# A change to a kernel

A Trainium2 kernel in raw Bass. Each change is traced through the code before it is run; then its result is given, and at the end why.

## The inputs

The reference program's inputs, by name, type and shape:

~~~text
x: float32 [12500, 96]
src: int32 [412500]
dst: int32 [412500]
edge_attr_4: float32 [412500, 4]
edge_weight1: float32 [412500, 1]
L0_gnn_W_l0: float32 [1, 96]
L0_gnn_b_l0: float32 [96]
L0_gnn_W_l1: float32 [96, 96]
L0_gnn_b_l1: float32 [96]
L0_gnn_W00: float32 [96, 96]
L0_gnn_b00: float32 [96]
L0_gnn_W01: float32 [96, 96]
L0_gnn_b01: float32 [96]
L0_gnn_W10: float32 [96, 96]
L0_gnn_b10: float32 [96]
L0_gnn_W11: float32 [96, 96]
L0_gnn_b11: float32 [96]
L1_gnn_W_node: float32 [96, 96]
L1_gnn_b_node: float32 [96]
L1_gnn_g_node: float32 [96]
L1_gnn_beta_node: float32 [96]
L1_gnn_W_edge: float32 [4, 96]
L1_gnn_b_edge: float32 [96]
L1_gnn_g_edge: float32 [96]
L1_gnn_beta_edge: float32 [96]
L1_gnn_W_msg: float32 [288, 96]
L1_gnn_b_msg: float32 [96]
L1_gnn_g_msg: float32 [96]
L1_gnn_beta_msg: float32 [96]
~~~

## The kernel

This version passes the check below. Parts that the changes do not touch are left out, as marked.

~~~python
from contextlib import ExitStack
import concourse.bass as bass
from concourse import mybir
F32 = mybir.dt.float32
BF16 = mybir.dt.bfloat16
I32 = mybir.dt.int32
ALU = mybir.AluOpType
ACT = mybir.ActivationFunctionType
AX_X = mybir.AxisListType.X
P = 128
T = 26
W = 112
R = 32
# ... lines 14 to 29 stand in the diff
    return CHUNKS[first][0], sum(CHUNKS[last])
def need(eng, sem, count):
    if not isinstance(count, int) or count > 0:
        eng.wait_ge(sem, count)
def opening(k):
    return isinstance(k, int) and k == 0
def repeat(eng, n, body):
# ... lines 37 to 40 left out
def phases(eng, iters, start, body):
    body(0, 0)
    for lo, hi, late in ((1, start, 0), (start, min(start + 1, iters), 1), (start + 1, iters, 2)):
        if lo < hi:
            with eng.Fori(lo, hi) as k:
                body(k, late)
class Marks:
    def __init__(self, sem, *names):
        self.sem, self.names = sem, names
    def of(self, ins):
        ins.then_inc(self.sem, 1)
# ... lines 52 to 63 stand in the diff
        for q in range(width):
            beside(k, late, q)
            for lag, stage in plan:
                if q >= lag:
                    stage(k, q - lag)
                elif not opening(k):
# ... lines 70 to 77 stand in the diff
                stage(iters - 1, width + q - lag)
def chunk(q):
    t0, nt = CHUNKS[q % NC_]
    return q // NC_, q % NC_, t0, nt
def gnn_kernel(nc, a, out):
    NPAD, C = a["x_rows"].shape
    N = a["nodes"]
    E = a["edges"]
    S = slabs_of(E)
    ITERS = S // U
    STEP = NODE_TILES * P
    STEPS = NPAD // STEP
    TILES = NPAD // P
    EPAD = S * T * P
    C1 = C + 1
    D = a["ea_nat"].shape[0]
    KW = a["w_hid0"].shape[0]
# ... lines 95 to 101 stand in the diff
    with ctx:
        def sb(name, shape, dt=F32, where=ctx):
            return where.enter_context(nc.sbuf_tensor(name, shape, dt))
        stage = [0]
        def pools(where, **banks):
            stage[0] += 1
            return {n: [where.enter_context(nc.psum_tensor(f"ps{stage[0]}_{n}{i}", [P, 512], F32)) for i in range(k)]
# ... lines 109 to 118 stand in the diff
        base_i = sb("base_i", [1, S], I32)
        base_all = sb("base_all", [P, S])
        fits = sb("fits", [1, 1], I32)
        ident = sb("ident", [P, P])
        node_row = sb("node_row", [P, P])
        first = sb("first", [P, TILES])
# ... lines 125 to 129 left out
        w_hid1 = sb("w_hid1", [KE + 1, C + R], BF16)
        w_e0 = sb("w_e0", [C1, C])
# ... lines 132 to 152 left out
        q_rows = nc.dram_tensor("q_rows", (NPAD, C), F32, kind="Internal").ap()
        w_parts = nc.dram_tensor("w_parts", (4, EPAD), BF16, kind="Internal").ap()
        ea_parts = nc.dram_tensor("ea_parts", (3 * D + 1, EPAD), BF16, kind="Internal").ap()
        nf_rows = nc.dram_tensor("nf_rows", (NPAD, C), F32, kind="Internal").ap()
        w_hid0_rows = nc.dram_tensor("w_hid0_rows", (KW, C), BF16, kind="Internal").ap()
        near = nc.dram_tensor("near", (S, T * P), BF16, kind="Internal").ap()
        def chain(eng, sem):
            count = [0]
            def go(ins):
                count[0] += 1
                ins.then_inc(sem, 1)
                return count[0]
            def done():
                eng.wait_ge(sem, count[0])
# ... lines 167 to 174 left out
        with ExitStack() as st:
# ... lines 176 to 185 left out
            due = sb("due", [1, S], F32, st)
# ... lines 187 to 197 left out
            block = st.enter_context(nc.Block())
            @block.sync
            def _(sp):
# ... lines 201 to 212 left out
            def _(act):
                act.dma_start(w_parts[3:4, :], a["is_edge"]).then_inc(s["ones"], 16)
                act.dma_start(ea_parts[3 * D:3 * D + 1, :], a["is_edge"]).then_inc(s["ones"], 16)
                act.wait_ge(s["ones"], 32)
            @block.tensor
            def _(pe):
# ... lines 219 to 223 left out
            def _(v):
# ... lines 225 to 256 left out
                v.wait_ge(s["near"], 16)
# ... lines 258 to 262 left out
                v.tensor_copy(near_b[:], near_f[:]).then_inc(s["near"], 16)
# ... lines 264 to 276 left out
        def edge_pass(name, table, y=None, split_edges=False, stats=False, last=False):
            K = KE + 1 if last else KW
            HC = C + R if last else C
            M = C1 if last else C
            with ExitStack() as st:
# ... lines 282 to 288 stand in the diff
                part0 = [sb(f"{name}_part0_{i}", [P, CH * C1], BF16, st) for i in range(NC_)]
                part1 = [sb(f"{name}_part1_{i}", [P, CH * C1], BF16, st) for i in range(2)]
                part2 = [sb(f"{name}_part2_{i}", [P, CH * C1], BF16, st) for i in range(2)]
                hot = [sb(f"{name}_hot{i}", [P, CH * P], BF16, st) for i in range(2)]
# ... lines 293 to 299 stand in the diff
                    tot = sb("tot", [P, 2 * C], F32, st)
                    mom = sb("mom", [P, 2 * C], F32, st)
                    var = sb("var", [P, C], F32, st)
# ... lines 303 to 309 stand in the diff
                    xs = sb("xs", [P, NODE_TILES * C], F32, st)
                    xt = sb("xt", [C1, STEP], F32, st)
                    parts_y = sb("parts_y", [P, NODE_TILES * 6], F32, st)
                    mv_y = sb("mv_y", [P, NODE_TILES * 2], F32, st)
                    rstd = sb("rstd", [P, NODE_TILES], F32, st)
                    shift = sb("shift", [P, NODE_TILES], F32, st)
                    nf = sb("nf", [P, NODE_TILES * C], F32, st)
# ... lines 317 to 322 left out
                if split_edges:
# ... lines 324 to 331 left out
                    hid_p = [sb(f"hid_p{i}", [KE, C], BF16, st) for i in range(3)]
                    hid_t = sb("hid_t", [KE, C], F32, st)
                    tail_f = sb("tail_f", [KE + 1, R], F32, st)
                    hid_loads = [(hid_f[0], a["w_hid0"]), (hid_f[1], a["w_hid1"]), (pick[0], a["pick0"]),
                                 (pick[1], a["pick1"]), (tail_f, a["tail"])]
                ps = pools(st, hid=2, pre=2, win=2, **(dict(feat=1, node=1) if stats else dict(f=1, tot=1) if last else dict(node=1)))
                s = Sems(st, name)
# ... lines 339 to 370 stand in the diff
                    act.wait_ge(s["hid"], n + 1)
                    need(act, s["pre"], free)
                    act.activation(hid[b][0:C, 0:nt * P], ps["hid"][b][0:C, 0:nt * P], ACT.Relu).then_inc(s["rhid"], 1)
                def relu_features(act, q, b, n, free):
                    nt = CHUNKS[q % NC_][1]
                    act.wait_ge(s["f"], n + 1)
                    need(act, s["bn"], free)
                    act.activation(feat[b][:, 0:nt * P], ps["feat"][0][0:C, 0:nt * P], ACT.Relu).then_inc(s["rf"], 1)
                def tiles_of(x, nt, stride):
                    return x[:].rearrange("p (t c) -> p t c", c=stride)[:, 0:nt, 0:C]
                def relu_message(act, j, q, b, n, free, part_free):
                    t0, nt = CHUNKS[q % NC_]
                    m3 = got[j][:, t0 * C:(t0 + nt) * C].rearrange("p (t c) -> p t c", c=C)
                    act.wait_ge(s["add"], n + 1)
# ... lines 385 to 387 left out
                    act.activation(tiles_of(part0[q % NC_], nt, C1), m3, ACT.Relu).then_inc(s["part0"], 1)
                def subtract_first(v, q, b, n, free):
                    nt = CHUNKS[q % NC_][1]
                    v.wait_ge(s["part0"], n + 1)
# ... lines 392 to 394 left out
                def second_part(act, q, b, n, free):
# ... lines 396 to 398 left out
                    act.copy(tiles_of(part1[b], nt, C1), tiles_of(rem[b], nt, C)).then_inc(s["part1"], 1)
                def third_part(v, q, b, n, free):
                    nt = CHUNKS[q % NC_][1]
                    v.wait_ge(s["part1"], n + 1)
                    need(v, s["seg"], free)
                    v.tensor_tensor(tiles_of(part2[b], nt, C1), tiles_of(rem[b], nt, C), tiles_of(part1[b], nt, C1),
                                    ALU.subtract).then_inc(s["part2"], 1)
                def sum_window(pe, bank, hot_b, width, parts, t, start, stop):
                    for i, part in enumerate(parts):
                        mm = pe.matmul(bank[0:M, 0:width], part[:, t * C1:t * C1 + M], hot_b[:, t * width:(t + 1) * width],
                                       start=start and i == 0, stop=stop and i == 2)
                    return mm
# ... lines 411 to 415 left out
                def batch_statistics(v, slab, q, b, n):
# ... lines 417 to 421 left out
                    v.bn_stats(parts[:, c * 6:(c + 1) * 6], feat[b][:, 0:nt * P]).then_inc(s["bn"], 1)
                    if c == NC_ - 1:
# ... lines 424 to 426 left out
                        v.bn_aggr(mv1[:], parts[:]).then_inc(s["flush"], 1)
                        v.wait_ge(s["flush"], slab + 1)
                        v.tensor_copy(slab_mv[:, bass.ds(slab * 2, 2)], mv1[:]).then_inc(s["keep"], 1)
                def add_gathered(v, j, q, b, n, inc=True):
                    t0, nt = CHUNKS[q % NC_]
                    v.wait_ge(s["pre"], n + 1)
                    at = got[j][:, t0 * C:(t0 + nt) * C]
                    ins = v.tensor_tensor(at, at, ps["pre"][b][:, 0:nt * C], ALU.add)
                    return ins.then_inc(s["add"], 1) if inc else ins
                def add_squares(v, q, b, n):
# ... lines 437 to 439 left out
                    v.tensor_tensor(sumsq[:, 0:nt * C], sumsq[:, 0:nt * C], sq[b][:, 0:nt * C], ALU.add).then_inc(s["sumsq"], 1)
                def prepare(v):
# ... lines 442 to 451 left out
                        go(v.memset(none[:], -3e38))
                        go(v.memset(zeros[:], 0.0))
                        for x in acc:
                            go(v.memset(x[:], 0.0))
                        done()
# ... lines 457 to 464 stand in the diff
                        v.wait_ge(s["wf"], 16)
                        split(go, done, v, w_f[:], [x[:] for x in w_p])
                        go(v.memset(w_hid1[:], 0.0))
                        go(v.memset(sums[C:C1, :], 0.0))
                        v.wait_ge(s["hf"], 16 * len(hid_loads))
                        for x, m, to in ((hid_f[0], pick[0], w_hid0[:]), (hid_f[1], pick[1], w_hid1[0:KE, 0:C])):
                            K = x.shape[0]
# ... lines 472 to 483 left out
                    v.sem_inc(s["step"], 1)
# ... lines 485 to 504 left out
                def norm_nodes(v):
# ... lines 506 to 518 left out
                    v.wait_ge(s["root"], 1)
                    go(v.reciprocal(var[:], var[:]))
                    done()
                    go(v.tensor_tensor(node_g[:], var[:], gb_node[:, 0:C], ALU.mult))
                    done()
                    go(v.tensor_tensor(var[:], mom[:, 0:C], node_g[:], ALU.mult))
# ... lines 525 to 531 stand in the diff
                on_dve = Marks(s["n_dve"], *(("rows",) if split_edges else ("scaled", "added") if last else
                                             ("y", "stat0", "stat1", "aggr0", "aggr1", "recip", "shift", "x0", "x1",
                                              "nf0", "nf1", "acc0", "acc1")))
                def node_cols(i):
                    return bass.ds(i * STEP, STEP)
                def node_y(i):
                    return y[:, bass.ds(i * (NODE_TILES * C), NODE_TILES * C)]
# ... lines 539 to 541 left out
                def load_features(sp, i):
                    sp.wait_ge(s["step"], i + 1)
                    sp.nop(nofuse=True)
                    sp.dma_start(nf_in[:].rearrange("p (t c) -> p t c", c=C),
                                 nf_rows[node_cols(i), :].rearrange("(t p) c -> p t c", p=P)).then_inc(s["n_in"], 16)
                def first_layer(i):
                    nc.tensor.wait_ge(s["step"], i + 1)
# ... lines 549 to 553 left out
                def turn_cols(i):
                    on_act.wait(nc.tensor, "sums", i)
                    for t in range(NODE_TILES):
                        mm = nc.tensor.transpose(ps["node"][0][:, t * C:(t + 1) * C], cols[:, t * P:(t + 1) * P], ident[0:C, 0:C])
                    on_pe.of(mm)
                def second_rows(i):
                    on_act.wait(nc.tensor, "z", i)
                    for t in range(NODE_TILES):
                        mm = nc.tensor.matmul(ps["node"][0][:, t * C:(t + 1) * C], z[:, t * P:(t + 1) * P], w_conv[l][1][:],
                                              start=True, stop=True)
                    on_pe.of(mm)
                def turn_x2(i):
                    on_dve.wait(nc.tensor, "x1", i)
                    for t in range(NODE_TILES):
                        mm = nc.tensor.transpose(ps["node"][0][0:C, t * P:(t + 1) * P], xs[:, t * C:(t + 1) * C], ident[:])
                    on_pe.of(mm)
                def message_products(i):
                    on_act.wait(nc.tensor, "xt", i)
                    for t in range(NODE_TILES):
                        mm = nc.tensor.matmul(ps["node"][0][:, t * 2 * C:(t + 1) * 2 * C], xt[:, t * P:(t + 1) * P],
                                              w_wide[:, 0:2 * C], start=True, stop=True)
                    on_pe.of(mm)
                def node_products(i):
                    on_act.wait(nc.tensor, "pq", i)
                    for t in range(NODE_TILES):
                        mm = nc.tensor.matmul(ps["node"][0][:, t * C:(t + 1) * C], xt[:, t * P:(t + 1) * P],
                                              w_wide[:, 2 * C:3 * C], start=True, stop=True)
                    on_pe.of(mm)
                def relu_z(i):
                    on_pe.wait(nc.scalar, "a", i)
                    on_act.of(nc.scalar.activation(z[0:C, :], ps["node"][0][0:C, 0:STEP], ACT.Relu, bias=b_conv[l][0][:]))
                def clear_sums(i):
# ... lines 586 to 594 left out
                def root_y(i):
                    on_dve.wait(nc.scalar, "aggr1", i)
                    on_act.of(nc.scalar.activation(rstd[:], mv_y[:].rearrange("p (t m) -> p m t", m=2)[:, 1, :], ACT.Sqrt, bias=eps[:]))
                def copy_x2(i):
# ... lines 599 to 602 left out
                def store_pq(i):
# ... lines 604 to 610 left out
                def square_nf(i):
# ... lines 612 to 615 left out
                def copy_rows(i):
                    on_pe.wait(nc.vector, "turn", i)
                    on_dve.of(nc.vector.tensor_copy(rows_out[:], ps["node"][0][:, 0:NODE_TILES * C]))
                def residual(i):
# ... lines 620 to 631 left out
                def layer_norm(i):
# ... lines 633 to 642 left out
                def relu_nf(i):
# ... lines 644 to 648 left out
                def add_nf(i):
# ... lines 650 to 654 left out
                def end_step(i):
# ... lines 656 to 658 left out
                    v.sem_inc(s["step"], 1)
                def add_features(i):
                    v = nc.vector
                    v.wait_ge(s["n_in"], 16 * (i + 1))
                    at = nf_in[:].rearrange("p (t c) -> p t c", c=C)
                    on_dve.of(v.tensor_tensor(at, at, node_g[:].unsqueeze(1).to_broadcast([P, NODE_TILES, C]), ALU.mult))
                    on_dve.wait(v, "scaled", i)
                    on_dve.of(v.tensor_tensor(node_y(i), node_y(i), nf_in[:], ALU.add))
                    on_dve.wait(v, "added", i)
                    v.sem_inc(s["step"], 1)
                def node_stages(eng):
                    if last:
                        return [(3, add_features)] if eng is nc.vector else []
                    if split_edges:
# ... lines 673 to 681 stand in the diff
                            if lo < STEPS:
                                with eng.Fori(lo, STEPS) as i:
                                    load_features(eng, i)
                        return
                    if eng is nc.gpsimd:
                        return
                    stages = node_stages(eng)
                    if eng is nc.tensor and not last:
                        for sem, count in summed:
                            eng.wait_ge(sem, count)
                        eng.nop(nofuse=True)
                    if stages and lo < STEPS:
                        with eng.Fori(lo, STEPS) as i:
# ... lines 695 to 720 stand in the diff
                        if split_edges:
                            load_piece(sp, k)
# ... lines 723 to 728 stand in the diff
                        if split_edges:
                            store_parts(sp, k)
                    phases(sp, ITERS, START, body)
                    if split_edges:
                        sp.wait_ge(s["init"], 1)
                        sp.dma_start(w_hid0_rows, w_hid0[:]).then_inc(s["whid"], 16)
                        sp.wait_ge(s["whid"], 16)
                        sp.wait_ge(s["eout"], 48 * ITERS)
                def load_piece(sp, k):
# ... lines 738 to 740 left out
                    sp.dma_start(e_f[:].rearrange("p (d i) -> p d i", d=D),
                                 a["ea_nat"][:, :, bass.ds(k * PIECE, PIECE)].rearrange("d p i -> p d i")).then_inc(s["ef"], 16)
# ... lines 743 to 761 left out
                def gpsimd_windows(gp):
                    def body(k):
                        for j in range(U):
                            for g, (_, end) in enumerate(GROUPS):
                                if not opening(k):
                                    gp.wait_ge(s["part0"], Q * (k - 1) + NC_ * j + end + 1)
                                if g == 0:
                                    gp.wait_ge(s[f"idx{j}"], 16 * (k + 1))
                                gp.nop(nofuse=True)
                                for t in range(*group_tiles(g)):
                                    gp.indirect_dma_start(got[j][:, t * C:(t + 1) * C], None, table,
                                                          bass.IndirectOffsetOnAxis(idx[j][:, t:t + 1], 0)
                                                          ).then_inc(s[f"got{j}{g}"], 16)
                    repeat(gp, ITERS, body)
# ... lines 776 to 788 stand in the diff
                        need(pe, s["add"], left(k, q))
# ... lines 790 to 813 stand in the diff
                    plan = [(0, lambda k, q: relu_hidden(act, q, q % 2, Q * k + q, left(k, q)))]
                    if stats:
                        plan += [(0, lambda k, q: relu_features(act, q, q % 2, Q * k + q, left(k, q)))]
                    def message(k, q):
                        part_free = Q * k + q - NC_ + 1
                        relu_message(act, chunk(q)[0], q, q % 2, Q * k + q, left(k, q), part_free)
# ... lines 820 to 824 left out
                def vector_windows(v):
                    def near_rows(k, q):
                        nt = chunk(q)[3]
                        v.wait_ge(s["hid"], Q * k + q + 1)
                        need(v, s["pre"], left(k, q))
                        v.tensor_scalar(hid[q % 2][C:C + R, 0:nt * P], ps["hid"][q % 2][C:C + R, 0:nt * P],
                                        0.0, None, ALU.is_equal).then_inc(s["hot_t"], 1)
                    def add_window(k, q):
                        j, c, _, _ = chunk(q)
# ... lines 834 to 843 stand in the diff
                        v.tensor_tensor(hot[q % 2][:, 0:nt * W].rearrange("p (t w) -> p t w", w=W),
                                        node_row[:, 0:W].unsqueeze(1).to_broadcast([P, nt, W]),
                                        rel[:, bass.ds((k * U + j) * T + t0, nt)].unsqueeze(2).to_broadcast([P, nt, W]),
                                        ALU.is_equal).then_inc(s["hot"], 1)
                    def add_rows(k, q):
                        j, c, _, _ = chunk(q)
                        for g, (start, _) in enumerate(GROUPS):
                            if c == start:
                                t0, t1 = group_tiles(g)
                                v.wait_ge(s[f"got{j}{g}"], 16 * (t1 - t0) * (k + 1))
                        add_gathered(v, j, q, q % 2, Q * k + q)
# ... lines 855 to 864 stand in the diff
                             (4, add_window), (2, one_hot)]
                    if stats:
                        plan += [(0, lambda k, q: batch_statistics(v, k * U + chunk(q)[0], q, q % 2, Q * k + q))]
                    plan += [(1, add_rows)]
                    if last:
                        plan += [(2, lambda k, q: add_squares(v, q, q % 2, Q * k + q))]
# ... lines 871 to 873 left out
                def sync_general(sp):
                    if split_edges:
# ... lines 876 to 883 left out
                        sp.wait_ge(s["eout"], 48 * ITERS)
                    def body(k):
                        if not opening(k):
                            sp.wait_ge(s["slab"], k)
# ... lines 888 to 891 left out
                def gpsimd_general(gp):
                    def body(k):
# ... lines 894 to 898 left out
                        for t in range(T):
                            gp.indirect_dma_start(got[0][:, t * C:(t + 1) * C], None, table,
                                                  bass.IndirectOffsetOnAxis(idx[0][:, t:t + 1], 0)).then_inc(s["got00"], 16)
                            if last:
                                gp.indirect_dma_start(got[1][:, t * C:(t + 1) * C], None, q_rows,
                                                      bass.IndirectOffsetOnAxis(q_idx[:, t:t + 1], 0)).then_inc(s["got10"], 16)
                    repeat(gp, S, body)
                def tensor_general(pe):
                    def body(k):
                        pe.wait_ge(s["row0"], ROWS * (k + 1))
                        if stats:
                            pe.wait_ge(s["srow0"], 48 * (k + 1))
                        for c, (t0, nt) in enumerate(CHUNKS):
# ... lines 912 to 917 left out
                            for t in range(nt):
                                mm = pe.matmul(ps["pre"][0][:, t * C:(t + 1) * C], hid[0][0:C if last else C1, t * P:(t + 1) * P],
                                               (w_e1 if last else w_e0)[:], start=True, stop=True)
                            mm.then_inc(s["pre"], 1)
                            pe.wait_ge(s["part2"], n + 1)
                            pe.nop(nofuse=True)
                            with pe.Fori(0, NW) as w:
                                pe.wait_ge(s["hot"], n * NW + w + 1)
                                for t in range(nt):
                                    mm = sum_window(pe, ps["win"][0], hot[0], P, (part0[c], part1[0], part2[0]), t,
                                                    t == 0, t == nt - 1)
                                mm.then_inc(s["win1"], 1)
# ... lines 930 to 943 left out
                def vector_general(v):
                    if split_edges:
                        repeat(v, ITERS, lambda k: split_piece(v, k))
                    def body(k):
                        need(v, s["slab"], k)
                        v.tensor_scalar(dst[:], rel[:, bass.ds(k * T, T)], base_all[:, bass.ds(k, 1)], None,
                                        ALU.add).then_inc(s["dst"], 1)
# ... lines 951 to 953 left out
                        for c, (t0, nt) in enumerate(CHUNKS):
                            n = k * NC_ + c
                            if last:
                                v.wait_ge(s["hid"], n + 1)
# ... lines 958 to 960 left out
                            if c == 0:
                                v.wait_ge(s["got00"], 16 * T * (k + 1))
                            if last:
                                if c == 0:
                                    v.wait_ge(s["got10"], 16 * T * (k + 1))
                                at = got[0][:, t0 * C:(t0 + nt) * C]
                                v.tensor_tensor(at, at, got[1][:, t0 * C:(t0 + nt) * C], ALU.add).then_inc(s["qadd"], 1)
                                v.wait_ge(s["qadd"], 2 * n + 1)
                                at3 = at.rearrange("p (t c) -> p t c", c=C)
                                v.tensor_tensor(at3, at3, c_all[:].unsqueeze(1).to_broadcast([P, nt, C]), ALU.add).then_inc(s["qadd"], 1)
# ... lines 971 to 974 left out
                            with v.Fori(0, NW) as w:
# ... lines 976 to 978 left out
                                v.tensor_tensor(hot[0][:, 0:nt * P].rearrange("p (t w) -> p t w", w=P),
                                                node_row[:].unsqueeze(1).to_broadcast([P, nt, P]),
                                                off[:, 0:nt].unsqueeze(2).to_broadcast([P, nt, P]),
                                                ALU.is_equal).then_inc(s["hot"], 1)
                                v.wait_ge(s["win1"], n * NW + w + 1)
                                at = sums[0:M, bass.ds(w * P, P)]
                                v.tensor_tensor(at, at, ps["win"][0][0:M, 0:P], ALU.add).then_inc(s["win0"], 1)
                                v.wait_ge(s["win0"], n * NW + w + 1)
                            if last:
                                add_squares(v, c, 0, n)
                        v.drain().then_inc(s["slab"], 1)
                    repeat(v, S, body)
                def both(eng, windows, general):
# ... lines 992 to 998 stand in the diff
                @block.sync
                def _(sp):
                    if split_edges:
                        sp.dma_start(w_f[:], a["w_nat"].rearrange("o p i -> (o p) i")).then_inc(s["wf"], 16)
                        for to, src in hid_loads:
                            sp.dma_start(to[:], src).then_inc(s["hf"], 16)
# ... lines 1005 to 1010 left out
                    if stats:
                        sp.wait_ge(s["step"], STEPS + 1)
                        sp.dma_start(p_rows[NPAD - 1:NPAD, :], none[:]).then_inc(s["pad"], 16)
                        sp.wait_ge(s["pad"], 16)
                @block.gpsimd
                def _(gp):
                    both(gp, gpsimd_windows, gpsimd_general)
                @block.tensor
                def _(pe):
# ... lines 1020 to 1031 left out
                def _(act):
# ... lines 1033 to 1044 left out
                def _(v):
                    prepare(v)
                    both(v, vector_windows, vector_general)
        def moments(v, ready, count, sem, k, y, parts, some, mv):
            n = UN * NODE_TILES
            v.wait_ge(ready, count)
            need(v, sem, (2 * n + 1) * k)
            for t in range(n):
                v.bn_stats(parts[:, t * 6:(t + 1) * 6], y[:, bass.ds((k * n + t) * C, C)]).then_inc(sem, 1)
            v.wait_ge(sem, (2 * n + 1) * k + n)
            v.nop(nofuse=True)
            for t in range(n):
                v.bn_aggr(some[:, 2 * t:2 * t + 2], parts[:, t * 6:(t + 1) * 6]).then_inc(sem, 1)
            v.wait_ge(sem, (2 * n + 1) * k + 2 * n)
            v.tensor_copy(mv[:, bass.ds(k * n * 2, n * 2)], some[:]).then_inc(sem, 1)
        def root(act, sem, mv, rstd):
            act.activation(rstd[:], mv[:].rearrange("p (t m) -> p m t", m=2)[:, 1, :], ACT.Sqrt, bias=eps[:]).then_inc(sem, 1)
        def scales(v, go, done, sem, mv, rstd, shift):
            v.wait_ge(sem, 1)
# ... lines 1064 to 1083 left out
        def finish(y, mv):
            with ExitStack() as st:
# ... lines 1086 to 1089 left out
                parts = sb("o_parts", [P, UN * NODE_TILES * 6], F32, st)
# ... lines 1091 to 1093 left out
                block = st.enter_context(nc.Block())
                n = UN * NODE_TILES
                iters = STEPS // UN
                @block.tensor
                def _(pe):
                    def add_up(k, q):
                        pe.wait_ge(s["sum"], UN * k + q + 1)
                        need(pe, s["y"], UN * k + q - 1)
                        for t in range(NODE_TILES):
                            mm = pe.matmul(ps["y"][q % 2][:, t * C:(t + 1) * C], part[q % 2][:, t * P:(t + 1) * P], w_fin[:],
                                           start=True, stop=True)
                        mm.then_inc(s["pe"], 1)
                    for i in range(CH):
                        mm = pe.matmul(ps["sq"][0][0:C, 0:1], sumsq[:, i * C:(i + 1) * C], ones[:, 0:1],
# ... lines 1108 to 1115 left out
                def _(act):
# ... lines 1117 to 1119 left out
                    def normalize(k):
                        for t in range(1, n, 2):
                            tile = k * n + t
                            at = y[:, bass.ds(tile * C, C)]
# ... lines 1124 to 1134 left out
                def _(v):
                    def add_products(k, q):
                        v.wait_ge(s["pe"], UN * k + q + 1)
                        at = y[:, bass.ds((k * UN + q) * NODE_TILES * C, NODE_TILES * C)]
# ... lines 1139 to 1141 left out
                    def normalize(k):
                        for t in range(0, n, 2):
                            tile = k * n + t
                            at = y[:, bass.ds(tile * C, C)]
                            v.tensor_scalar(at, at, rstd[:, bass.ds(tile, 1)], shift[:, bass.ds(tile, 1)],
                                            ALU.mult, ALU.add).then_inc(s["n0"], 1)
# ... lines 1148 to 1171 left out
                def _(sp):
                    def store(k):
# ... lines 1174 to 1176 left out
                        sp.dma_start(out[bass.ds(k * n * P, n * P), :].rearrange("(t p) c -> p t c", p=P),
                                     y[:, bass.ds(k * n * C, n * C)].rearrange("p (t c) -> p t c", c=C)).then_inc(s["out"], 16)
                    repeat(sp, iters, store)
                    sp.wait_ge(s["out"], 16 * iters)
# ... lines 1181 to 1185 left out
def kernel(x, src, dst, edge_attr_4, edge_weight1, **w):
# ... lines 1187 to 1189 left out
    N, C = x.shape
    E = src.shape[0]
    S = slabs_of(E)
    EPAD = S * T * P
    NPAD = -(-N // (UN * NODE_TILES * P)) * UN * NODE_TILES * P
# ... lines 1195 to 1198 left out
    def row(v):
        return np.asarray(v).reshape(1, -1)
    def col(v):
        return np.asarray(v).reshape(-1, 1)
    def parts_of(W, b):
        return np.tile(np.concatenate([W, W, W, b]), (3, 1))
    D = edge_attr_4.shape[1]
    rows = padded(x, NPAD, 0)
# ... lines 1207 to 1214 stand in the diff
    W_msg = np.asarray(w["L1_gnn_W_msg"])
    zero = np.zeros((1, C), f32)
    arrays = {
        "x_rows": rows,
        "x_tiles": rows.reshape(-1, P, C).transpose(1, 0, 2).reshape(P, -1),
        "x_cols": rows.T,
# ... lines 1221 to 1230 left out
        "node_row": np.tile(np.arange(P, dtype=f32), (P, 1)),
        "is_node": (np.arange(NPAD) < N).astype(f32).reshape(-1, P).T,
        "first": np.tile(np.arange(0, NPAD, P, dtype=f32), (P, 1)),
# ... lines 1234 to 1258 left out
~~~

## The check

Each version is built for the chip and then run in the instruction-level simulator with its race detector on. The run must end, and the outputs must be finite and agree with the reference within bounds. A version can fail by a data race, a semaphore race, a deadlock, NaN or inf, wrong values, a read of memory that it has not written, or a refusal by the build. The simulator fills memory that was never written with NaN and refuses most reads of bytes that still belong to an earlier tile. The race detector takes semaphore waits and drains, with what follows from them, as order. Queue order serves between TensorE's matmuls and transposes, except in the row-tile case below; on another engine it does not order a compute instruction's write after an earlier compute instruction's read, whatever the distance. It also counts as data races, when nothing orders them, two engines on one PSUM bank and 32-partition quadrant, reads included; two matmuls from different row tiles of one tiling mode into one bank and quadrant; and two Pool instructions in which different Q7 cores both read or both write the same 16 partitions, the cores being counted from each operand's start partition. A wait on an engine's compute instruction covers its earlier compute instructions. Most reads of SBUF or PSUM bytes last written under another tensor's name are refused, padding included.

## Change 1, to the kernel above

~~~diff
--- before.py
+++ after.py
@@ -14,16 +14,19 @@
 CH = 4
 CHUNKS = [(t, min(CH, T - t)) for t in range(0, T, CH)]
 NC_ = len(CHUNKS)
-U = 2
+U = 4
+HALF = 2
 Q = U * NC_
+QH = HALF * NC_
 NODE_TILES = 2
 UN = 10
 EPS = 1e-5
 def slabs_of(edges):
     return -(-edges // (T * P * U)) * U
 def inner_steps(n, npad, slabs):
-    iters, step = slabs // U, NODE_TILES * P
-    return max(min((n * (iters - 1) // iters - P) // step, npad // step, iters - 1), 0)
+    halves, step = slabs // HALF, NODE_TILES * P
+    steps = min((n * (halves - 1) // halves - P) // step, npad // step, halves - 1)
+    return max(steps // (U // HALF) * (U // HALF), 0)
 GROUPS = [(0, (NC_ + 1) // 2 - 1), ((NC_ + 1) // 2, NC_ - 1)]
 def group_tiles(g):
     first, last = GROUPS[g]
@@ -52,12 +55,15 @@
     def wait(self, eng, name, i):
         eng.wait_ge(self.sem, len(self.names) * i + self.names.index(name) + 1)
 def staged(eng, iters, width, plan, ahead=None, start=None, side=()):
+    parts = U // HALF
+    half = width // parts
     def beside(k, late, q):
+        h, at = q // half, q % half
         for place, stage in side:
-            if late > 0 and place == q:
-                stage(k - start)
-            if late > 1 and place == q + width:
-                stage(k - start - 1)
+            if late > 0 and place == at:
+                stage((k - start) * parts + h)
+            if (late > 1 or (late and h)) and place == at + half:
+                stage((k - start) * parts + h - 1)
     def body(k, late):
         if ahead:
             ahead(k)
@@ -70,8 +76,8 @@
                     stage(k - 1, q - lag + width)
     phases(eng, iters, iters if start is None else start, body)
     for place, stage in side:
-        if place >= width and start < iters:
-            stage(iters - 1 - start)
+        if place >= half and start < iters:
+            stage((iters - start) * parts - 1)
     for q in range(max(lag for lag, _ in plan)):
         for lag, stage in plan:
             if q < lag:
@@ -95,7 +101,8 @@
     KE = a["w_hid1"].shape[0]
     HEADS = S * NC_
     COLS = EPAD // P
-    FIRST = ITERS - inner_steps(N, NPAD, S)
+    PAIRS = U // HALF
+    FIRST = ITERS - inner_steps(N, NPAD, S) // PAIRS
     PIECE = COLS // ITERS
     assert STEPS % UN == 0 and COLS % ITERS == 0 and S <= P and N < NPAD and C + R <= P
     ctx = ExitStack()
@@ -109,10 +116,14 @@
                     for n, k in banks.items()}
         class Sems(dict):
             def __init__(self, where, block):
-                self.where, self.block = where, block
+                self.block = block
+                where.callback(self.clear)
             def __missing__(self, n):
-                self[n] = self.where.enter_context(nc.semaphore(f"{self.block}_{n}"))
+                self[n] = nc.alloc_semaphore(f"{self.block}_{n}")
                 return self[n]
+            def clear(self):
+                nc.clear_and_free_semaphores(list(self.values()))
+                nc.all_engine_barrier()
         sums = sb("sums", [C1, NPAD])
         rel = sb("rel", [P, S * T])
         head_i = sb("head_i", [1, HEADS], I32)
@@ -282,7 +293,7 @@
                 idx = [sb(f"{name}_idx{j}", [P, T], I32, st) for j in range(U)]
                 got = [sb(f"{name}_got{j}", [P, T * C], F32, st) for j in range(U)]
                 AT = 64 if stats else 0
-                row = [sb(f"{name}_row{j}", [AT + K, T * P], BF16, st) for j in range(U)]
+                row = [sb(f"{name}_row{r}", [AT + K, T * P], BF16, st) for r in range(HALF)]
                 hid = [sb(f"{name}_hid{i}", [P, CH * P], F32, st) for i in range(2)]
                 msg = [sb(f"{name}_msg{i}", [P, CH * C], F32, st) for i in range(2)]
                 rem = [sb(f"{name}_rem{i}", [P, CH * C], F32, st) for i in range(2)]
@@ -293,7 +304,7 @@
                 dst = sb(f"{name}_dst", [P, T], F32, st)
                 off = sb(f"{name}_off", [P, CH], F32, st)
                 if last:
-                    w_q = [sb(f"{name}_w_q{j}", [P, NC_ * C], F32, st) for j in range(U)]
+                    w_q = [sb(f"{name}_w_q{r}", [P, NC_ * C], F32, st) for r in range(HALF)]
                     sq = [sb(f"{name}_sq{i}", [P, CH * C], F32, st) for i in range(2)]
                     spread = sb("spread", [C, P], F32, st)
                     slab_sq = sb("slab_sq", [C, S], F32, st)
@@ -303,7 +314,7 @@
                     nf_in = sb("nf_in", [P, NODE_TILES * C], F32, st)
                     q_idx = sb(f"{name}_q_idx", [P, T], I32, st)
                 if stats:
-                    srow = [row[j][0:KE, :] for j in range(U)]
+                    srow = [row[r][0:KE, :] for r in range(HALF)]
                     feat = [sb(f"{name}_feat{i}", [C, CH * P], F32, st) for i in range(2)]
                     parts = sb(f"{name}_parts", [C, NC_ * 6], F32, st)
                     mv1 = sb(f"{name}_mv1", [C, 2], F32, st)
@@ -339,32 +350,34 @@
                 block = st.enter_context(nc.Block())
                 def left(k, q):
                     return Q * k + q - 1
-                def load_rows(sp, j, slab):
+                def turn(k, j):
+                    return PAIRS * k + j // HALF
+                def load_rows(sp, r, slab):
                     src, n = (ea_parts, 3 * D + 1) if last else (w_parts, 4)
                     at = bass.ds(slab * (T * P), T * P)
                     for i in range(3):
-                        sp.dma_start(row[j][AT + i * n:AT + (i + 1) * n, :], src[:, at]).then_inc(s[f"row{j}"], 16)
+                        sp.dma_start(row[r][AT + i * n:AT + (i + 1) * n, :], src[:, at]).then_inc(s[f"row{r}"], 16)
                     if last:
-                        sp.dma_start(row[j][KE:KE + 1, :], near[bass.ds(slab, 1), :]).then_inc(s[f"row{j}"], 16)
+                        sp.dma_start(row[r][KE:KE + 1, :], near[bass.ds(slab, 1), :]).then_inc(s[f"row{r}"], 16)
                     if stats:
                         for i in range(3):
                             n = 3 * D + 1
-                            sp.dma_start(srow[j][i * n:(i + 1) * n, :], ea_parts[:, at]).then_inc(s[f"srow{j}"], 16)
+                            sp.dma_start(srow[r][i * n:(i + 1) * n, :], ea_parts[:, at]).then_inc(s[f"srow{r}"], 16)
                 ROWS = 16 * (4 if last else 3)
                 def load_idx(sp, j, slab):
                     sp.dma_start(idx[j][:], a["src_t"][bass.ds(slab, 1)].rearrange("s p t -> (s p) t")).then_inc(s[f"idx{j}"], 16)
                 w_hid = w_hid1 if last else w_hid0_at if stats else w_hid0
-                def hidden(pe, j, q, b, n, free):
+                def hidden(pe, r, q, b, n, free):
                     t0, nt = CHUNKS[q % NC_]
                     need(pe, s["rhid"], free)
                     if last:
                         need(pe, s["hot_t"], free)
-                    pe.matmul(ps["hid"][b][0:HC, 0:nt * P], w_hid[:], row[j][AT:AT + K, t0 * P:(t0 + nt) * P],
+                    pe.matmul(ps["hid"][b][0:HC, 0:nt * P], w_hid[:], row[r][AT:AT + K, t0 * P:(t0 + nt) * P],
                               start=True, stop=True).then_inc(s["hid"], 1)
-                def features(pe, j, q, b, n, free):
+                def features(pe, r, q, b, n, free):
                     t0, nt = CHUNKS[q % NC_]
                     need(pe, s["rf"], n)
-                    pe.matmul(ps["feat"][0][0:C, 0:nt * P], w_hid1[0:KE, 0:C], srow[j][:, t0 * P:(t0 + nt) * P],
+                    pe.matmul(ps["feat"][0][0:C, 0:nt * P], w_hid1[0:KE, 0:C], srow[r][:, t0 * P:(t0 + nt) * P],
                               start=True, stop=True).then_inc(s["f"], 1)
                 def relu_hidden(act, q, b, n, free):
                     nt = CHUNKS[q % NC_][1]
@@ -457,8 +470,8 @@
                     if last:
                         fold_edges(v)
                         norm_nodes(v)
-                        for j in range(U):
-                            v.tensor_copy(w_q[j][0:C, :].rearrange("p (k c) -> p k c", c=C),
+                        for r in range(HALF):
+                            v.tensor_copy(w_q[r][0:C, :].rearrange("p (k c) -> p k c", c=C),
                                           w_e1[:].unsqueeze(1).to_broadcast([C, NC_, C]))
                     if split_edges:
                         go, done = chain(v, s["wcut"])
@@ -525,7 +538,7 @@
                     done()
                     go(v.tensor_tensor(node_b[:], gb_node[:, C:2 * C], var[:], ALU.subtract))
                     done()
-                START = max(1, ITERS - STEPS) if last else FIRST
+                START = max(1, ITERS - STEPS // PAIRS) if last else FIRST
                 l = 1 if stats else 0
                 on_pe = Marks(s["n_pe"], *(("a", "b", "turn") if split_edges else ("a", "b", "turn", "pq", "nf")))
                 on_act = Marks(s["n_act"], *(("z", "cols", "sums") if split_edges else ("z", "clear", "root", "y", "xt", "pq", "sq")))
@@ -673,9 +686,9 @@
                         return {nc.tensor: [(4, first_layer), (6, second_cols), (8, turn_cols)],
                                 nc.scalar: [(5, relu_z), (7, relu_cols), (10, store_h1)],
                                 nc.vector: [(9, copy_rows), (13, end_step)]}[eng]
-                    return {nc.tensor: [(4, first_layer), (6, second_rows), (10, turn_x2), (12, message_products), (Q, node_products)],
-                            nc.scalar: [(5, relu_z), (5, clear_sums), (8, root_y), (11, copy_x2), (13, store_pq), (Q + 2, square_nf)],
-                            nc.vector: [(7, residual), (9, layer_norm), (Q + 1, relu_nf), (Q + 3, add_nf), (Q + 3, end_step)]}[eng]
+                    return {nc.tensor: [(4, first_layer), (6, second_rows), (10, turn_x2), (12, message_products), (QH, node_products)],
+                            nc.scalar: [(5, relu_z), (5, clear_sums), (8, root_y), (11, copy_x2), (13, store_pq), (QH + 2, square_nf)],
+                            nc.vector: [(7, residual), (9, layer_norm), (QH + 1, relu_nf), (QH + 3, add_nf), (QH + 3, end_step)]}[eng]
                 def node_steps(eng, lo, summed):
                     if eng is nc.sync:
                         if last:
@@ -695,26 +708,29 @@
                             for _, stage in stages:
                                 stage(i)
                 def sync_windows(sp):
-                    def free(sem, k, j, c):
-                        if not opening(k):
-                            sp.wait_ge(s[sem], Q * (k - 1) + NC_ * j + c + 1)
+                    def free(sem, k, j):
+                        if not opening(k) or j >= HALF:
+                            sp.wait_ge(s[sem], Q * k + NC_ * (j - HALF + 1))
                             sp.nop(nofuse=True)
                     def slab_idx(k, j):
-                        free("add", k, j, GROUPS[-1][0])
+                        if not opening(k):
+                            for g in range(len(GROUPS)):
+                                t0, t1 = group_tiles(g)
+                                sp.wait_ge(s[f"got{j}{g}"], 16 * (t1 - t0) * k)
+                                sp.nop(nofuse=True)
                         load_idx(sp, j, k * U + j)
                     def slab_rows(k, j):
-                        free("hid", k, j, NC_ - 1)
+                        r = j % HALF
+                        free("hid", k, j)
                         if stats:
-                            free("f", k, j, NC_ - 1)
-                        load_rows(sp, j, k * U + j)
+                            free("f", k, j)
+                        load_rows(sp, r, k * U + j)
                         if last:
-                            free("pre", k, j, NC_ - 1)
+                            free("pre", k, j)
                             for c in range(NC_):
                                 h = sp.value_load(head_i[0:1, bass.ds((k * U + j) * NC_ + c, 1)], min_val=0, max_val=N - R)
-                                sp.dma_start(w_q[j][C:C + R, c * C:(c + 1) * C], q_rows[bass.ds(h, R), :]).then_inc(s[f"q{j}"], 16)
+                                sp.dma_start(w_q[r][C:C + R, c * C:(c + 1) * C], q_rows[bass.ds(h, R), :]).then_inc(s[f"q{r}"], 16)
                     def body(k, late):
-                        if late and last:
-                            load_features(sp, k - START)
                         if opening(k):
                             for j in range(U):
                                 slab_idx(k, j)
@@ -723,6 +739,8 @@
                             if opening(k):
                                 sp.wait_ge(s["wout"], 48)
                         for j in range(U):
+                            if late and last and j % HALF == 0:
+                                load_features(sp, (k - START) * PAIRS + j // HALF)
                             if not opening(k):
                                 slab_idx(k, j)
                             slab_rows(k, j)
@@ -776,13 +794,14 @@
                 def tensor_windows(pe):
                     def hidden_rows(k, q):
                         j, c, _, _ = chunk(q)
+                        r = j % HALF
                         if c == 0:
-                            pe.wait_ge(s[f"row{j}"], ROWS * (k + 1))
-                        hidden(pe, j, q, q % 2, Q * k + q, left(k, q))
+                            pe.wait_ge(s[f"row{r}"], ROWS * (turn(k, j) + 1))
+                        hidden(pe, r, q, q % 2, Q * k + q, left(k, q))
                         if stats:
                             if c == 0:
-                                pe.wait_ge(s[f"srow{j}"], 48 * (k + 1))
-                            features(pe, j, q, q % 2, Q * k + q, left(k, q))
+                                pe.wait_ge(s[f"srow{r}"], 48 * (turn(k, j) + 1))
+                            features(pe, r, q, q % 2, Q * k + q, left(k, q))
                     def pre(k, q):
                         j, c, t0, nt = chunk(q)
                         pe.wait_ge(s["rhid"], Q * k + q + 1)
@@ -790,24 +809,25 @@
                         if last:
                             pe.wait_ge(s["hot_t"], Q * k + q + 1)
                             if c == 0:
-                                pe.wait_ge(s[f"qc{j}"], k + 1)
+                                pe.wait_ge(s[f"qc{j % HALF}"], turn(k, j) + 1)
                         for t in range(nt):
                             mm = pe.matmul(ps["pre"][q % 2][:, t * C:(t + 1) * C], hid[q % 2][0:P if last else C1, t * P:(t + 1) * P],
-                                           w_q[j][:, c * C:(c + 1) * C] if last else w_e0[:], start=True, stop=True)
+                                           w_q[j % HALF][:, c * C:(c + 1) * C] if last else w_e0[:], start=True, stop=True)
                         mm.then_inc(s["pre"], 1)
                     def segment(k, q):
                         j, c, t0, nt = chunk(q)
+                        r = j % HALF
                         if c == 0:
-                            need(pe, s[f"win{j}"], k)
+                            need(pe, s[f"win{r}"], turn(k, j))
                         pe.wait_ge(s["part2"], Q * k + q + 1)
                         pe.wait_ge(s["hot"], Q * k + q + 1)
                         for t in range(nt):
-                            mm = sum_window(pe, ps["win"][j], hot[q % 2], W, (part0[q % NC_], part1[q % 2], part2[q % 2]), t,
+                            mm = sum_window(pe, ps["win"][r], hot[q % 2], W, (part0[q % NC_], part1[q % 2], part2[q % 2]), t,
                                             t0 + t == 0, t0 + t == T - 1)
                         mm.then_inc(s["seg"], 1)
                     def summed(i):
-                        for j in range(U):
-                            pe.wait_ge(s[f"win{j}"], i + START)
+                        for r in range(HALF):
+                            pe.wait_ge(s[f"win{r}"], i + START * PAIRS)
                     staged(pe, ITERS, Q, [(0, hidden_rows), (1, pre), (3, segment)],
                            start=START, side=([] if last else [(4, summed)]) + node_stages(pe))
                 def scalar_windows(act):
@@ -834,10 +854,11 @@
                         if c < NC_ - 1:
                             return
                         b = v.value_load(base_i[0:1, bass.ds(k * U + j, 1)], min_val=0, max_val=N - W)
+                        r = j % HALF
                         v.wait_ge(s["seg"], Q * k + q + 1)
-                        need(v, s[f"win{1 - j}"], k + j)
+                        need(v, s[f"win{1 - r}"], turn(k, j) + r)
                         at = sums[0:M, bass.ds(b, W)]
-                        v.tensor_tensor(at, at, ps["win"][j][0:M, 0:W], ALU.add).then_inc(s[f"win{j}"], 1)
+                        v.tensor_tensor(at, at, ps["win"][r][0:M, 0:W], ALU.add).then_inc(s[f"win{r}"], 1)
                     def one_hot(k, q):
                         j, _, t0, nt = chunk(q)
                         need(v, s["seg"], left(k, q))
@@ -855,10 +876,11 @@
                     def add_constants(k, q):
                         j, c, _, _ = chunk(q)
                         if c == 0:
-                            v.wait_ge(s[f"q{j}"], 16 * NC_ * (k + 1))
-                            at = w_q[j][C:C + R, :].rearrange("p (k c) -> p k c", c=C)
+                            r = j % HALF
+                            v.wait_ge(s[f"q{r}"], 16 * NC_ * (turn(k, j) + 1))
+                            at = w_q[r][C:C + R, :].rearrange("p (k c) -> p k c", c=C)
                             v.tensor_tensor(at, at, c_all[C:C + R, :].unsqueeze(1).to_broadcast([R, NC_, C]),
-                                            ALU.add).then_inc(s[f"qc{j}"], 1)
+                                            ALU.add).then_inc(s[f"qc{r}"], 1)
                     plan = [(0, near_rows), (0, add_constants)] if last else []
                     plan += [(2, lambda k, q: subtract_first(v, q, q % 2, Q * k + q, left(k, q))),
                              (3, lambda k, q: third_part(v, q, q % 2, Q * k + q, left(k, q))),
@@ -992,7 +1014,7 @@
                     flag = eng.value_load(fits[:], min_val=0, max_val=1)
                     with eng.If(flag == 1):
                         windows(eng)
-                        node_steps(eng, ITERS - START, [(s[f"win{j}"], ITERS) for j in range(U)])
+                        node_steps(eng, (ITERS - START) * PAIRS, [(s[f"win{r}"], ITERS * PAIRS) for r in range(HALF)])
                     with eng.Else():
                         general(eng)
                         node_steps(eng, 0, [(s["slab"], S)])
@@ -1207,8 +1229,8 @@
     src_p = padded(src, EPAD, NPAD - 1).reshape(S, T, P)
     dst_p = padded(dst, EPAD, -1).reshape(S, T, P)
     heads = dst_p[:, ::CH, 0]
-    first_iter = S // U - inner_steps(N, NPAD, S)
-    due = ((np.arange(S) // U - first_iter + 1) * NODE_TILES * P).astype(f32).reshape(1, -1)
+    first_half = S // HALF - inner_steps(N, NPAD, S)
+    due = ((np.arange(S) // HALF - first_half + 1) * NODE_TILES * P).astype(f32).reshape(1, -1)
     tail = np.zeros((3 * (3 * D + 1) + 1, R), f32)
     tail[3 * D] = -np.arange(R)
     tail[-1] = 1
~~~

### Trace

1. The hunks, in order.
 - Constants: `U` 2→4, `HALF=2`, `Q=28`, `QH=14`; `NC_` stays 7. `inner_steps` counts half-iterations and rounds down to even.
 - `staged`: side stages run once per half.
 - `FIRST` divides by `PAIRS`.
 - `Sems`: `alloc_semaphore`, cleared together in a callback.
 - `row`, `srow`, `w_q` hold two buffers; `idx`, `got` become four. `turn(k, j)` added; `load_rows`, `hidden`, `features` take `r`.
 - `prepare` fills two `w_q`; `START` of the last pass changes; node stages use `QH`.
 - `sync_windows`: new `free`, `slab_idx`, `load_features` placement.
 - PE and DVE: `row{r}`, `srow{r}`, `q{r}`, `qc{r}`, `win{r}` counted by `turn`.
 - Final `node_steps` counts; host `due`.

2. Side stages. For `width` 28, `half` is 14. At k = START, q = 4, `h` = 0, place 4 runs step 0; at q = 18 it runs step 1; at q = 4 of START+1, step 2. Place 17 (`QH + 3`) matches `at + half` at q = 17 with `late and h`: step (k-START)*2. At q = 3 of the next k, `late > 1` gives (k-START)*2 - 1. The last one is met after the loop by `stage((iters - start) * parts - 1)`. Every step runs once and in order on each engine, so `Marks` counts, which multiply by `i`, stay in step. `finish` uses width 10, where half is 5; the printed plan stages do not depend on it.

3. Does START reach 0? `steps` ≤ halves-1 = 2*ITERS-1, rounded down to at most 2*ITERS-2, so `FIRST` ≥ 1. With inner steps 0, `FIRST` = ITERS, `late` loops are empty, and `start < iters` is false. In the last pass `STEPS` is a multiple of 10, so `STEPS // PAIRS` is exact and the tail `(ITERS - START) * PAIRS` never exceeds STEPS.

4. Do node steps read columns that later slabs still add to? Step i runs in global half H = 2*START+i. Host: `first_half = S // HALF - inner_steps` = 2*ITERS - inner = 2*FIRST, so `due` for slabs of half H is (i+1)*STEP, exactly the end of the columns taken. `summed(i)` waits `win{r}` ≥ i + 2*START = H: each bank added once per half, so all earlier halves are in. The previous half's last `segment` is at place 2 and its `add_window` at place 3, before PE's place 4. No cycle, no early read.

5. Two-slot `row`. Slab j=2 of k=0: `not opening(k) or j >= HALF` is true, wait `hid` ≥ 28*0 + 7*(2-2+1) = 7, the end of slab 0. j=3: 14. k=1, j=0: 28 - 7 = 21, the end of slab 2; j=1: 28, the end of slab 3. Middle k=5, j=2: 147 = 140+7. Every count is the previous user of that slot. With `stats`, `free("f", k, j)` guards `srow` the same way, before either write is issued.

6. Shared semaphore `row0`: could j=2's increments satisfy the wait for j=0? PE waits `ROWS * (turn + 1)` with turn 0, 1, 2, 3 for (0,0), (0,2), (1,0), (1,2). The DMA for turn 1 is issued only after `hid` ≥ 7, which PE raises after passing the turn-0 wait. The Trainium skill's DMA page warns about two DMAs in flight on one semaphore; within a turn the full total is awaited, and turns never overlap. `srow0` follows from `f` likewise.

7. `w_q`. Load of (k,2) waits `pre` ≥ 28k+7, after the last matmul reading `w_q[0]` for slab 0. PE's matmul waited `qc0` ≥ turn+1, raised by the in-place add, which waited `q0` ≥ 112*(turn+1). So write, add, read and rewrite form one chain, and `q0` increments of the next turn cannot precede the present wait. Rows 0:C of both buffers are still filled by `prepare`. No rows past C+R exist to be initialised, since C is 96 and C+R is P; hunks keep that extent.

8. `idx` reuse. Formerly guarded by `add`, now by gather completions: `s[f"got{j}{g}"]` ≥ 16*(t1-t0)*k, with 16 and 10 tiles. At k=1: 256 and 160, the full count of iteration 0. Gathers of iteration 1 need `idx{j}` ≥ 32, which follows this wait, so nothing else can fill the count. Complete gathers have read their offsets, so the rewrite is ordered. `got[j]` itself is still released by `part0` ≥ 28(k-1)+7j+end+1.

9. Deadlock through sync's in-order queue? At (k,0) it waits for gathers (k-1,0), which need `part0` from k-2, then `hid` 28(k-1)+21. Rows for all of k-1 were already issued, so PE can get there. At (k,2) `load_features` for step 2(k-START)+1 waits `step` ≥ i+1, raised by `add_features` at DVE place 3 of the same k; that needs only slab 0 and the features loaded at j=0. At (k,0) the prior step is at DVE q = 17 of k-1. At (k,2) `pre` ≥ 28k+7 is met at PE step 7, while DVE needs `q0` at step 14. At (k+1,1) `pre` ≥ 28(k+1) is met at PE q = 0 of k+1, while `qc1` is needed for q = 7. No wait depends on work behind it.

10. Split pass. `PIECE = COLS // ITERS` doubles to 104. Load is at the start of the body, store at its end; sync now stalls on `hid` ≥ 28k+14 between them. PE needs DVE for that, and DVE's piece k needs `ef` of k (issued first) and at most the store of k-1. Buffer sizes and split lines are left out.

11. `win`. `segment` waits `win{r}` ≥ turn: (0,0) skips, (0,2) waits 1, (1,0) waits 2. `add_window` for r=0 waits `win1` ≥ turn, for r=1 waits `win0` ≥ turn+1, so adds into `sums` alternate strictly 0,1,0,1 with a semaphore between DVE neighbours. PE cannot rewrite the bank while DVE reads it, since its first matmul waits for that very add. The after-loop wait `ITERS * PAIRS` equals the final value.

12. Parity. `q % 2` buffers carry over as Q = 28 is even; `part0[q % NC_]` carries over as 28 is a multiple of 7. Slab index `k*U + j` runs to S-1, S being a multiple of 4. `chunk(q)[0]` reaches 3, within `got` and `idx`. The general path uses only indices 0 and 1, still present.

13. `Sems.clear`. In `edge_pass` the callback is registered before the block is entered, so the ExitStack ends the block first, clears next, then puts `all_engine_barrier()` before the next pass. Whether block exit orders all waits before the clear is the builder's matter and is not printed. Six extra names (`idx2`, `idx3`, four `got`) are few, and they are freed per pass.

14. Space: two more `got` of 104*C bytes... corrected: 26*C*4 = 104*C bytes each, so 208*C in all, at most 20 KB for C = 96. The total cannot be formed, since several tiles are left out. Head `value_load`s per sync body go from 14 to 28; register recycling is not visible.

15. Weighing. Every recomputed count agrees with its buffer's previous user, the side stages reproduce the earlier spacing per half, and no cycle appears. The riskiest new access is the reload of `row[r]` within one iteration, closed by `sp.wait_ge(s[sem], Q * k + NC_ * (j - HALF + 1))`. What remains is unseen: space, registers, handling of up to three wholly padded slabs, and the clear. The forecast is a pass.

Verdict before the run: it passes the check (chance of passing: 80 in 100).

### Result

The version passed the check.

## Why change 1 passed

A near version deadlocked:

~~~text
DeadlockException: Deadlock detected!
simulate(): machine quiescent with 15 timeline(s) still parked — deadlock:
  Core 0: PE waits for DVE, DVE waits for ACT, ACT waits for PE.
  The program has branches, so an instruction said to be still to come may never run.
  Core 0: PE is stuck at I-12183 (Matmult, kernel.py:558): conv1_step (Sem181) is 1 and must be >= 2. DVE I-18674 (EventSemaphore, just before kernel.py:402) would add 1, but comes 457 instructions after I-17628, where DVE is stuck; 2 more instructions would add to it.
[cut]
~~~

From that version to this one:

~~~diff
--- before.py
+++ after.py
@@ -117,8 +117,12 @@
         class Sems(dict):
             def __init__(self, where, block):
-                self.where, self.block = where, block
+                self.block = block
+                where.callback(self.clear)
             def __missing__(self, n):
-                self[n] = self.where.enter_context(nc.semaphore(f"{self.block}_{n}"))
+                self[n] = nc.alloc_semaphore(f"{self.block}_{n}")
                 return self[n]
+            def clear(self):
+                nc.clear_and_free_semaphores(list(self.values()))
+                nc.all_engine_barrier()
         sums = sb("sums", [C1, NPAD])
         rel = sb("rel", [P, S * T])
@@ -683,7 +687,7 @@
                                 nc.scalar: [(5, relu_z), (7, relu_cols), (10, store_h1)],
                                 nc.vector: [(9, copy_rows), (13, end_step)]}[eng]
-                    return {nc.tensor: [(4, first_layer), (6, second_rows), (10, turn_x2), (12, message_products), (Q, node_products)],
-                            nc.scalar: [(5, relu_z), (5, clear_sums), (8, root_y), (11, copy_x2), (13, store_pq), (Q + 2, square_nf)],
-                            nc.vector: [(7, residual), (9, layer_norm), (Q + 1, relu_nf), (Q + 3, add_nf), (Q + 3, end_step)]}[eng]
+                    return {nc.tensor: [(4, first_layer), (6, second_rows), (10, turn_x2), (12, message_products), (QH, node_products)],
+                            nc.scalar: [(5, relu_z), (5, clear_sums), (8, root_y), (11, copy_x2), (13, store_pq), (QH + 2, square_nf)],
+                            nc.vector: [(7, residual), (9, layer_norm), (QH + 1, relu_nf), (QH + 3, add_nf), (QH + 3, end_step)]}[eng]
                 def node_steps(eng, lo, summed):
                     if eng is nc.sync:
@@ -714,5 +718,5 @@
                                 t0, t1 = group_tiles(g)
                                 sp.wait_ge(s[f"got{j}{g}"], 16 * (t1 - t0) * k)
-                            sp.nop(nofuse=True)
+                                sp.nop(nofuse=True)
                         load_idx(sp, j, k * U + j)
                     def slab_rows(k, j):
~~~

The riskiest place is `staged`, which now matches a side stage by `place == at` or `place == at + half`. With `width` 28 and `parts` 2, `half` is 14 and `at` runs 0 to 13, so only places 0 to 27 can match. The deferred node stages sit at `QH`, `QH + 1`, `QH + 2` and `QH + 3`, that is 14 to 17. They match at positions 0 to 3 of the next half, so `end_step` of step i runs before `first_layer` of step i+1 at position 4.

The near version kept `Q`, `Q + 1`, `Q + 2` and `Q + 3`, places 28 to 31. None can match inside the loop; after it, `if place >= half` runs only the last step. So `sem_inc(s["step"], 1)` in `end_step` never follows step 0. The message fits: `conv1_step` holds the 1 from `prepare`, and PE needs 2, the `i + 1` of step 1. PE was at `first_layer` of step 1: by the diffs' line counts, line 558 of that version comes right after its wait on `step`, and only i = 1 asks for 2. PE, DVE and ACT then wait in a ring.

In the kernel before the change `width` was `Q` itself, so `place == q + width` met place 14 at q = 0. The rule comes from the code; the message confirms it.

On a chip. No chip run of this version is shown, and a pass in the simulator leaves that open.

The trace in hindsight. The forecast was right. Step 2 decided it: it ran place 17 to q = 17 and found every step once and in order. The final step ranks the `row[r]` reload as riskiest, which the near run does not bear out, but that ordering is sound too. Steps 10, 13 and 14 rested partly on what is not printed: the split piece, the block exit before the clear, and the space total. The pass settles these for the build and the simulator only, along with the register use left open in steps 14 and 15.

To carry over. When a software-pipelined loop is cut into shorter periods, check each deferred stage's place against the new range of `at + half`, since a place beyond it is silently skipped until after the loop.
